# A change to a kernel

A Trainium2 kernel in raw Bass. Each change is traced through the code before it is run; then its result is given, and at the end why.

## The inputs

From the reference program:

~~~python
kernel_name = 'mk_seq_preln_d1_jaxref_r4_0b0ce3'
~~~

The reference program's inputs, by name, type and shape:

~~~text
L0_attn_x: float32 [4, 2048, 256]
L0_attn_splat_centers: float32 [16, 16, 16]
L0_attn_splat_deltas: float32 [16, 16, 16]
L0_attn_splat_log_scales: float32 [16, 16]
L0_attn_splat_log_amplitudes: float32 [16, 16]
L0_attn_movement_scale: float32 []
L0_attn_temperature: float32 []
L0_attn_qkv_w: float32 [768, 256]
L0_attn_out_w: float32 [256, 256]
L0_ffn_W_r: float32 [256, 256]
L0_ffn_W_k: float32 [256, 256]
L0_ffn_W_v: float32 [256, 256]
L0_ffn_mu_r: float32 [256]
L0_ffn_mu_k: float32 [256]
~~~

## The kernel

This version passes the check below. Parts that the changes do not touch are left out, as marked.

~~~python
from contextlib import ExitStack
import itertools
import concourse.bass as bass
from concourse import mybir
ALU = mybir.AluOpType
ACT = mybir.ActivationFunctionType
AX = mybir.AxisListType
F32 = mybir.dt.float32
F32R = mybir.dt.float32r
I32 = mybir.dt.int32
P = 128
S = 16
HEADS = 4
CHUNK = 512
NB = 4
NC = 4
KT = 16
SLICES = 8
TT = 4
HALVES = 2
STAGES = 4
UNITS = NB * STAGES * NC
TICKS = UNITS * KT
RING = 3
PROB_SLOTS = 4
# ... lines 26 to 35 left out
SHIFT_ROW = TERMS * S
ROWS = SHIFT_ROW + 1
PREP_STEPS = ("k0", "q0", "value0", "dist_k0", "dist_q0", "k1", "q1", "value1", "dist_k1", "dist_q1")
LATE_STEPS = ("k1", "q1", "dist_k1", "dist_q1")
FFN_STEPS = ("out0", "out1", "turn0", "turn1", "r0", "r1", "k0", "k1", "v0", "v1")
FFN_AFTER = {"out1": (("out0", 0),), "turn0": (("out1", 4),), "turn1": (("turn0", 0),), "r0": (("turn1", 4),), "r1": (("r0", 0),),
             "k0": (("r1", 0),), "k1": (("k0", 0),), "v0": (("k1", 2),), "v1": (("v0", 0),)}
# ... lines 43 to 57 left out
EVENT_TICKS = TICKS + 24
# ... lines 59 to 61 left out
FIRST = ("turn00", "turn01", "k0", "q0", "value00", "value01", "turn10", "turn11", "k1", "value10", "value11",
         "q1", "dist_k0", "dist_q0", "turn20", "turn21", "k2", "dist_k1", "dist_q1", "q2", "value20", "value21",
         "turn30", "turn31", "k3", "dist_k2", "dist_q2", "q3", "value30", "value31", "dist_k3", "dist_q3")
FIRST_NO = {name: n for n, name in enumerate(FIRST)}
FIRST_PARTS = 8
FIRST_EXPS = 4
# ... lines 68 to 73 stand in the diff
        for s in range(STAGES):
            if b == NB - 1 and s >= 2:
                continue
            order += [(b, s, i) for i in range(NC)]
    for i in range(NC):
        order += [(NB - 1, 2, i), (NB - 1, 3, i)]
    return order
UNIT = unit_order()
UNIT_OF = {which: u for u, which in enumerate(UNIT)}
FIRST_UNIT = {(b, s): min(UNIT_OF[b, s, i] for i in range(NC)) for b in range(NB) for s in range(STAGES)}
FINAL_UNIT = {(b, s): max(UNIT_OF[b, s, i] for i in range(NC)) for b in range(NB) for s in range(STAGES)}
def name_of(gap):
    return 3 * (gap // 2) if gap % 2 else 3 * (gap // 2) - 1
GAPS = 2 * (TICKS - 1) // 3 + 2
def max_gap(u):
    gap = 0
    while name_of(gap) < KT * (u - 1) + 4:
        gap += 2
    return gap
def steps_of(task):
    if task == LAST_BUT:
# ... lines 95 to 100 left out
def crosses_unit(gap):
    return {KT - 1: 1, 0: -1}.get((3 * (gap // 2) - 1) % KT, 0)
def rate_of(gap):
    tick = name_of(gap)
# ... lines 105 to 109 left out
def lay_side_work():
# ... lines 111 to 115 left out
    def done(task, name):
        return name not in left[task]
    def after(task, name, ticks=0):
# ... lines 119 to 140 left out
        return max(after(task, of, ticks) for of, ticks in FFN_AFTER[name])
# ... lines 142 to 155 left out
    credit, pair, spent = 0.0, 0.0, 0.0
    for gap in range(2, GAPS):
        tick = name_of(gap)
# ... lines 159 to 188 left out
PIECES_AT, SPAN, STEP_NO, PREPS, FFNS = lay_side_work()
# ... lines 190 to 195 left out
def end(task, name):
    return SPAN[task, name][1]
# ... lines 198 to 221 left out
    for tick, item in placed:
# ... lines 223 to 229 left out
def stage_tick(b, s):
    before = (b, s - 2) if s >= 2 else (b - 1, s + 2)
    tick = KT * (FINAL_UNIT[before] + 1) + 2 if before in FINAL_UNIT else KT + 4
    if b or s >= 2:
        tick = max([tick] + [split_tick(*weighed(b, s, i), 1) + 4 for i in range(NC)])
    if b:
        tick = max(tick, end(("prep", b, NC - 1), "value1") + 3)
    last = KT * FIRST_UNIT[b, s] - 12
    tick = next((t for t in range(tick, last) if not any(t <= begin(task, "out0") - 5 < t + 9 for task in FFNS)), tick)
    assert tick < KT * FIRST_UNIT[b, s] - 10, (b, s, tick)
# ... lines 240 to 245 left out
def queries_tick(u):
    b, s, i = UNIT[u]
    tick = max_tick(b, s) if u == FIRST_UNIT[b, s] else KT * (u - 1) + 1
    which = weighed(b, s, i)
    if which:
        tick = max(tick, split_tick(*which, 1) + 3)
    assert tick < KT * u - 5, (u, tick)
    return tick
LATER_STAGES = sorted([which for which in FIRST_UNIT if which != (0, 0)], key=FIRST_UNIT.get)
STAGE_NO = {which: n for n, which in enumerate(sorted(FIRST_UNIT, key=FIRST_UNIT.get))}
STAGE_AT = beside((part_tick(b, s, i), (b, s, i)) for b, s in LATER_STAGES for i in range(NC))
# ... lines 257 to 262 stand in the diff
def norm_tick(task):
    return max(begin(task, "k0") - 5, 1)
def x_tick(task):
    n = NORMED.index(task)
    return max(begin(task, "k0") - 24, norm_tick(NORMED[n - 1]) + 2 if n else 0)
# ... lines 268 to 275 left out
V_AT = beside((end(task, "value1") + 2, task) for task in NORMED)
FFN_AT = beside((begin(task, "out0") - 5, task) for task in FFNS)
FFN_LN_AT = beside((end(task, "out1") + (1, 1, 2, 3)[part], (task, part)) for task in FFNS for part in range(4))
MIX_AT = beside((later(end(task, "turn1") + (1, 1, 2, 3)[part]), (task, part)) for task in FFNS if task != LAST_BUT for part in range(4))
GATE_AT = beside((gap_of(end(task, name)), (task, name)) for task in FFNS if task != LAST_BUT for name in ("r0", "r1"))
DONE_AT = beside((end(task, "v1") + 1, task) for task in FFNS if task != LAST_BUT)
# ... lines 282 to 286 left out
    for task, name, part in PIECES_AT.get(name_of(gap), ()):
# ... lines 288 to 298 left out
def values_in(gap):
    m, odd = divmod(gap, 2)
# ... lines 301 to 306 left out
        self.before, self.steps = before, 0
# ... lines 308 to 312 left out
def preln_block(nc, x, x_columns, qkv_wT, out_wT, r_wT, k_wT, v_wT, cen_hds, del_hds, cen_hsd, del_hsd,
                log_scales, log_amps, movement, temperature, mu_r, mu_k, ident_in, headmask_in, out):
    D = x.shape[2]
    T = x.shape[1]
    assert x.shape == (NB, NC * CHUNK, HALVES * P)
    with ExitStack() as ctx:
        def sb(name, shape, dt=F32):
            return ctx.enter_context(nc.sbuf_tensor(name, shape, dt))
        def sem(name):
            return ctx.enter_context(nc.semaphore(name))
        wqkv = sb("wqkv", [P, HALVES, 3 * D])
        wout = sb("wout", [P, HALVES, D])
        wout_last = sb("wout_last", [P, 2, D])
        wr = sb("wr", [P, HALVES, D])
        wk = sb("wk", [P, HALVES, D])
        wv = sb("wv", [P, HALVES, D])
# ... lines 329 to 341 left out
        mu = sb("mu", [P, 2, HALVES])
# ... lines 343 to 350 left out
        o_raw = sb("o_raw", [P, 2, CHUNK])
        den_all = sb("den_all", [P, CHUNK])
# ... lines 353 to 363 left out
        attn = sb("attn", [P, HALVES, CHUNK])
        x_ffn = sb("x_ffn", [P, 2, TT, D])
        h_ffn = sb("h_ffn", [P, TT, D])
        h2_t = sb("h2_t", [P, HALVES, 1 + CHUNK])
        mixed_r = sb("mixed_r", [P, HALVES, CHUNK])
        mixed_k = sb("mixed_k", [P, HALVES, CHUNK])
        tmp = sb("tmp", [P, 2, CHUNK])
        k_act = sb("k_act", [P, HALVES, CHUNK])
        gate_in = sb("gate_in", [P, TT, D])
        gate = sb("gate", [P, TT, D])
# ... lines 374 to 383 left out
        ps_scores = ctx.enter_context(nc.psum_tensor("ps_scores", [P, RING, 2, CHUNK], F32))
        ps_pv = ctx.enter_context(nc.psum_tensor("ps_pv", [P, CHUNK], F32))
        ps_step = ctx.enter_context(nc.psum_tensor("ps_step", [P, CHUNK], F32))
        banks = [ps_scores[:, n // 2, n % 2, :] for n in range(6)] + [ps_pv[:, :], ps_step[:, :]]
# ... lines 388 to 398 left out
        v_kept = nc.dram_tensor("v_kept", [NB, STAGES, T, HEADS * S], F32, kind="Internal").ap()
        attn_kept = nc.dram_tensor("attn_kept", [NB, D, T], F32, kind="Internal").ap()
# ... lines 401 to 424 left out
        step_mm = sem("step_mm")
        step_free = sem("step_free")
# ... lines 427 to 440 left out
        pv_done = sem("pv_done")
        pv_free = sem("pv_free")
        den_spread = sem("den_spread")
        den_inverted = sem("den_inverted")
        scaled = sem("scaled")
        attn_stored = [sem("attn_stored_even"), sem("attn_stored_odd")]
        attn_loaded = sem("attn_loaded")
# ... lines 448 to 451 left out
        finished = sem("finished")
        out_stored = sem("out_stored")
        last_mm = sem("last_mm")
        last_copied = sem("last_copied")
# ... lines 456 to 462 stand in the diff
        max_free = sem("max_free")
        max_stored = sem("max_stored")
        MIX = 9
        MAX_TILES = KT * (HEADS * NC + 1)
        MAX_FREED = KT * (HEADS * (NC + 1) + 1)
# ... lines 468 to 470 left out
        ATTN = 16 * 4
# ... lines 472 to 485 left out
        def x_rows_of(what, b, i):
            return what[b, i * CHUNK:(i + 1) * CHUNK, :].rearrange("(n p) d -> p n d", p=P)
        last_tmp = [tmp[:, 0, :], tmp[:, 1, :], qk[:, 0, :], qk[:, 1, :]]
        block = ctx.enter_context(nc.Block())
        @block.sync
        def _(sp):
            def store_parts(b, i, half, before):
                rows = slice(half * P, (half + 1) * P)
                at = slice(i * CHUNK, (i + 1) * CHUNK)
# ... lines 495 to 501 left out
            def store_v(b, i, of, stored):
                for s in range(STAGES):
                    rows = v_kept[b, s, i * CHUNK:(i + 1) * CHUNK, :].rearrange("(n p) e -> p n e", p=P)
                    sp.dma_start(out=rows, in_=of[:, :, HEADS * S * s:HEADS * S * (s + 1)]).then_inc(stored, 16)
            def aug_rows(dram, b, s, at, e):
                half, odd = s // 2, s % 2
                rows = dram[b, half * P:(half + 1) * P, :, at]
# ... lines 509 to 513 left out
            def load_q(u, loaded):
                b, s, i = UNIT[u]
                at = slice(i * CHUNK, (i + 1) * CHUNK)
# ... lines 517 to 522 left out
            def load_v(b, s, first, count):
                odd = s % 2
                rows = v_kept[b, s, first * P:(first + count) * P, :].rearrange("(n p) e -> p n e", p=P)
                to = vals[:, odd, first:first + count, S * odd:S * odd + S, :].rearrange("p n d c -> p n (d c)")
# ... lines 527 to 531 left out
            def max_pass(b, s, u):
                sp.wait_ge(k_loaded[s % 2], LOADS_K * NC * stage_count(b, s))
                stage = STAGE_NO[b, s]
                half, odd = s // 2, s % 2
# ... lines 536 to 557 left out
            for e in range(2):
                rows = k_aug[64 * e + SHIFT_ROW:64 * e + ROWS, :, :, :].rearrange("p a b t -> p (a b t)").bitcast(F32)
# ... lines 560 to 564 left out
            for which in range(2):
                for c in range(HEADS):
                    rows = slice(32 * c + S * which, 32 * c + S * which + S)
                    sp.dma_start(out=wout_last[rows, which, :], in_=out_wT[P + rows.start:P + rows.stop, :]).then_inc(ffn_weights_loaded, 16)
            for i in range(NC + 1):
# ... lines 570 to 575 left out
                if i:
# ... lines 577 to 581 left out
                    sp.wait_ge(first_v_stored[(i - 1) % 2], 16 * STAGES * ((i + 1) // 2))
# ... lines 583 to 593 left out
            def store_attn(u):
                b, s, i = UNIT[u]
                half, odd = s // 2, s % 2
                sp.wait_ge(scaled, u + 1)
                for c in range(HEADS):
                    row = half * P + 32 * c + S * odd
                    sp.dma_start(out=attn_kept[b, row:row + S, i * CHUNK:(i + 1) * CHUNK],
                                 in_=o_raw[32 * c + S * odd:32 * c + S * odd + S, u % 2, :]).then_inc(attn_stored[u % 2], 16)
            for tick in range(EVENT_TICKS):
                for task in X_AT.get(tick, ()):
                    sp.wait_ge(prep_ln, ln_before(task))
                    b, i = task[1:]
                    at = slice(i * CHUNK, (i + 1) * CHUNK)
                    sp.dma_start(out=x_prep[:, :, :], in_=x[b, at, :].rearrange("(p n) d -> p n d", n=TT)).then_inc(x_loaded, 16)
                    if NORM_NO[task] == 1:
                        sp.wait_ge(first_mm, FIRST_NO["turn01"] + 1)
                    else:
                        before = (NORMED[NORM_NO[task] - 3], "value1") if NORM_NO[task] > 2 else (PREPS[0], "q1")
# ... lines 612 to 618 stand in the diff
                    sp.wait_ge(step_free, STEP_NO[task, "value1"] + 1)
                    store_v(*task[1:], v_rows, v_stored)
                for b, s, i in STAGE_AT.get(tick, ()):
                    before = (b, s - 2) if s >= 2 else (b - 1, s + 2)
                    sp.wait_ge(parts_stored, stored_count(b, s, NC - 1) if b or s >= 2 else PARTS * FIRST_PARTS)
                    if b:
                        sp.wait_ge(v_stored, 16 * STAGES * NC * b)
                    if before in FINAL_UNIT:
                        sp.wait_ge(scores_ready, 2 * KT * (FINAL_UNIT[before] + 1))
                        sp.wait_ge(pv_done, FINAL_UNIT[before] + 1)
                    load_k(b, s, slice(i * CHUNK, (i + 1) * CHUNK))
# ... lines 630 to 633 left out
                for u in QUERIES_AT.get(tick, ()):
                    b, s, i = UNIT[u]
                    sp.wait_ge(parts_stored, stored_count(b, s, i))
                    if u >= 2:
                        sp.wait_ge(scores_ready, 2 * KT * (u - 1))
                    load_q(u, q_loaded[u % 2])
                for task in FFN_AT.get(tick, ()):
                    n = FFN_NO[task]
                    b, i = task[1:]
                    if n >= 2:
                        sp.wait_ge(finished, n - 1)
                    sp.dma_start(out=x_ffn[:, n % 2, :, :], in_=x_rows_of(x, b, i)).then_inc(x_ffn_loaded[n % 2], 16)
                    done = max(UNIT_OF[b, s, i] for s in range(STAGES))
                    for odd in range(2):
                        sp.wait_ge(attn_stored[odd], ATTN * ((done - odd) // 2 + 1))
                    if n:
                        sp.wait_ge(step_mm, STEP_NO[FFNS[n - 1], "out1"] + 1)
                    sp.dma_start(out=attn[:, :, :], in_=attn_kept[b, :, i * CHUNK:(i + 1) * CHUNK].rearrange("(a p) t -> p a t", p=P)
                                 ).then_inc(attn_loaded, 16)
                for task in STATS_OUT_AT.get(tick, ()):
                    sp.wait_ge(prep_ln, ln_before(task) + STAT_STEPS)
                    sp.dma_start(out=norm_rows.rearrange("w (p n) -> p w n", n=TT), in_=norm[:, :, :]).then_inc(norm_stored, 16)
# ... lines 656 to 682 stand in the diff
                u, kt, pair = g // (2 * KT), g % (2 * KT) // 2, g % 2
                b, s, _ = UNIT[u]
                if g % (2 * KT) == 0:
                    pe.wait_ge(q_loaded[u % 2], LOADS_Q * (u // 2 + 1))
                    if u and u == FIRST_UNIT[b, s]:
# ... lines 688 to 690 left out
                for e in range(2):
                    rows = slice(64 * e, 64 * e + ROWS)
                    mm = pe.matmul(ps_scores[:, g % RING, e, :], k_aug[rows, s % 2, pair, kt * P:(kt + 1) * P],
                                   q_aug[rows, u % 2, pair, :], start=True, stop=True)
                mm.then_inc(scores_ready, 1)
            def values(tick, slices):
                u, kt = tick // KT, tick % KT
                b, s, _ = UNIT[u]
                at = slice(slices[0] * CHUNK // SLICES, (slices[-1] + 1) * CHUNK // SLICES)
                if slices[0] == 0:
                    pe.wait_ge(probs_ready, 2 * tick + 2)
                if kt == 0 and slices[0] == 0:
                    if u:
                        pe.wait_ge(pv_free, u)
# ... lines 705 to 709 left out
                for c in range(HEADS):
                    mm = pe.matmul(ps_pv[32 * c:32 * c + 32, at], vals[:, s % 2, kt, :, c], probs[:, tick % PROB_SLOTS, c, at],
                                   start=(kt == 0), stop=(kt == KT - 1))
                if kt == KT - 1:
                    mm.then_inc(pv_done, 1)
            def turn(src, half, bank):
                for n in range(TT):
                    mm = pe.transpose(bank[:, n * P:(n + 1) * P], src[:, n, half * P:(half + 1) * P], ident[:, :])
                return mm
            def rows_out(lhs, w, n, cols, bank):
                at = n % 2 * D
                for half in range(HALVES):
                    mm = pe.matmul(bank[:, at:at + D], lhs[:, half, n * P:(n + 1) * P], w[:, half, cols:cols + D],
                                   start=(half == 0), stop=(half == HALVES - 1))
                return mm
# ... lines 725 to 730 left out
            def quarters(out, lhs, rhs, start, stop):
                for c in range(4):
                    mm = pe.matmul(out[32 * c:32 * c + 32, :], lhs[:, 32 * c:32 * c + 32], rhs, start=start, stop=stop)
# ... lines 734 to 736 left out
            def rows_in_quarters(lhs, w, pair, first, last, cols):
                n, half, at = columns_of(first, last)
                rows = (2 * pair + n) * P
                return quarters(ps_step[:, n * D + at.start:n * D + at.stop], lhs[:, half, rows:rows + P],
                                w[:, half, cols + at.start:cols + at.stop], first == 0, last == 7)
            def columns_in_quarters(w, cols, rhs, first, last):
                n, half, at = columns_of(first, last)
                at = slice(n * D + at.start, n * D + at.stop)
                return quarters(ps_step[:, at], w[:, half, cols:cols + P], rhs[:, half, at], first == 0, last == 7)
            def distances_in_quarters(side, index, first, last):
                at = slice(first * P, (last + 1) * P)
                for c in range(4):
                    mm = pe.matmul(ps_step[32 * c:32 * c + 32, at], packed_w[:, index, 32 * c:32 * c + 32],
                                   packed[:, side, c // 2, at], start=True, stop=True)
                return mm
            def prep_piece(task, name, first, last):
# ... lines 753 to 756 left out
                index = int(name[-1])
                if kind == "prep" and name == "k0" and first == 0:
                    pe.wait_ge(prep_ln, ln_before(task) + NORM_STEPS)
                if name.startswith("value"):
                    mm = rows_in_quarters(src, wqkv, index, first, last, 2 * D)
                elif name.startswith("dist"):
# ... lines 763 to 767 left out
                    mm = distances_in_quarters(side, index, first, last)
                else:
                    cols = (0 if name[0] == "q" else D) + index * P
                    mm = columns_in_quarters(wqkv, cols, src, first, last)
                if last == pieces_of(name) - 1:
                    mm.then_inc(step_mm, 1)
            def ffn_product(name, part, bank):
                index = int(name[-1])
# ... lines 776 to 784 left out
            def ffn_piece(task, name, first, last):
# ... lines 786 to 800 left out
                index = int(name[-1])
                if name.startswith("turn"):
                    mm = turn(h_ffn, index, ps_step[:, :])
                elif name.startswith("out"):
                    mm = rows_in_quarters(attn, wout, index, first, last, 0)
                elif name.startswith("r"):
                    mm = rows_in_quarters(mixed_r, wr, index, first, last, 0)
                elif name.startswith("k"):
                    mm = columns_in_quarters(wk, index * P, mixed_k, first, last)
                else:
                    mm = rows_in_quarters(k_act, wv, index, first, last, 0)
                if last == pieces_of(name) - 1:
                    mm.then_inc(step_mm, 1)
            def max_pass(b, s, u, gap):
# ... lines 815 to 818 left out
                with pe.Fori(0, KT) as qt:
                    pe.wait_ge(max_free, MAX_FREED * stage + (HEADS * (NC + 1) + 1) * qt + 1)
                    pe.wait_ge(max_q_loaded, 32 * (KT * stage + qt + 1) + again)
                    for c in range(HEADS):
                        rows = slice(64 * (c % 2), 64 * (c % 2) + SHIFT_ROW)
# ... lines 824 to 852 left out
            def first_project(which, i):
# ... lines 854 to 856 left out
                for half in range(HALVES):
                    mm = columns_out(wqkv, D if which == "k" else 0, first_t[i][:, half, :], half, bank)
                mm.then_inc(first_mm, 1)
            def first_values(i):
                for pair in range(2):
                    bank = first_bank(f"value{i}{pair}")
                    for n in range(2):
                        mm = rows_out(first_t[i], wqkv, 2 * pair + n, 2 * D, bank)
# ... lines 865 to 885 left out
            for half in range(HALVES):
                mm = pe.matmul(ps_setup[0:1, half * P:(half + 1) * P], bound[:, half:half + 1], ident[:, :],
# ... lines 888 to 914 left out
            for gap in range(GAPS):
# ... lines 916 to 918 left out
                for g in range(3 * gap, min(3 * gap + 3, 2 * TICKS)):
# ... lines 920 to 934 left out
            n = FFN_NO[LAST]
            def closing(name, bank):
                for part in range(1 if name.startswith("turn") else 2):
                    mm = ffn_product(name, part, banks[bank])
                mm.then_inc(last_mm, 1)
# ... lines 940 to 949 stand in the diff
                    mm = pe.matmul(banks[t][:, 0:D], o_raw[:, (UNITS - 1) % 2, t * P:(t + 1) * P], wout_last[:, 1, :],
# ... lines 951 to 964 stand in the diff
            closing("turn1", 5)
            pe.wait_ge(last_evicted, 2)
# ... lines 967 to 983 stand in the diff
                           (params[:, 0:1], movement.broadcast_to([P, 1])), (inv_var[:, :], log_scales),
                           (cen_t[:, :, :], cen_hds.rearrange("(a p) s -> p a s", p=P)),
                           (del_t[:, :, :], del_hds.rearrange("(a p) s -> p a s", p=P)),
                           (cen_n[:, :, :], cen_hsd.rearrange("(a p) s -> p a s", p=P)),
                           (del_n[:, :, :], del_hsd.rearrange("(a p) s -> p a s", p=P)),
                           (mu[:, 0, :], mu_r), (mu[:, 1, :], mu_k)):
                act.dma_start(out=to, in_=of).then_inc(consts_loaded, 16)
# ... lines 991 to 995 left out
            def copy(name, to, func=ACT.Copy):
                bank = banks[FIRST_NO[name] % 8]
                act.wait_ge(first_mm, FIRST_NO[name] + 1)
                act.activation(to, bank if len(to.shape) == 2 else bank.rearrange("p (n d) -> p n d", d=D), func).then_inc(first_copied, 1)
# ... lines 1000 to 1008 left out
            def first_values(i):
                if i >= 2:
                    act.wait_ge(first_v_stored[i % 2], 16 * STAGES * (i // 2))
                for pair in range(2):
                    copy(f"value{i}{pair}", first_v[i % 2][:, 2 * pair:2 * pair + 2, :])
            def first_weights(i):
                act.wait_ge(first_summed, 2 * (i + 1))
                act.activation(weight[:, :, :], weight[:, :, :], ACT.Exp, scale=inv_var[:, 0:1]).then_inc(weighted, 1)
# ... lines 1017 to 1041 left out
            for gap in range(GAPS):
                for g in range(3 * gap, min(3 * gap + 3, 2 * TICKS)):
                    exponentials(g)
                for task, name in GATE_AT.get(gap, ()):
                    two = slice(2 * int(name[1]), 2 * int(name[1]) + 2)
                    act.wait_ge(step_mm, STEP_NO[task, name] + 1)
                    act.activation(gate[:, two, :], ps_step[:, :].rearrange("p (n d) -> p n d", d=D), ACT.Tanh, scale=0.5).then_inc(step_free, 1)
                for task, half, side in WEIGH_AT.get(gap, ()):
                    act.wait_ge(step_free, STEP_NO[task, f"dist_{'kq'[side]}{half}"] + 1)
                    act.activation(weight[:, side, :], weight[:, side, :], ACT.Exp, scale=inv_var[:, half:half + 1]).then_inc(weighted, 1)
            def last_turned(first):
                for half in range(HALVES):
                    act.wait_ge(last_mm, first + half)
                    act.activation(h2_t[:, half, 1:1 + CHUNK], banks[4 + half], ACT.Copy).then_inc(last_copied, 1)
            def last_old(which):
# ... lines 1057 to 1066 stand in the diff
            before = FFNS[FFN_NO[LAST_BUT] - 1]
            act.wait_ge(last_mixed, 1)
            last_turned(1)
# ... lines 1070 to 1089 stand in the diff
            for pair, bank in ((0, 4), (1, 5)):
                act.wait_ge(last_mm, 15 + pair)
                last_gate(pair, bank)
        @block.gpsimd
        def _(pool):
            pool.memset(wout_last[:, :, :], 0.0).then_inc(zeros_set, 1)
            pool.wait_ge(zeros_set, 1)
            for odd in range(2):
                pool.memset(vals[:, odd, :, S * (1 - odd):S * (2 - odd), :], 1.0).then_inc(zeros_set, 1)
                pool.wait_ge(zeros_set, odd + 2)
            pool.memset(packed_w[:, :, :], 0.0).then_inc(packed_set, 1)
            for tick in range(TICKS):
                for task, name in EVICT_AT.get(tick, ()):
                    if (task, name) in SQUARE_NO:
                        side = int(name[0] == "q")
                        pool.wait_ge(step_free, STEP_NO[task, name] + 1)
# ... lines 1106 to 1109 left out
                        for c in range(4):
                            b, a = divmod(c, 2)
                            of = qk[32 * c:32 * c + 32, side, :]
                            pool.tensor_tensor(packed[64 * a + 32:64 * a + 64, side, b, :], of, of, ALU.mult).then_inc(squared, 1)
                            pool.wait_ge(squared, 4 * SQUARE_NO[task, name] + c + 1)
                    if task[0] == "ffn" and name in ("k0", "k1"):
                        half = int(name[1])
# ... lines 1117 to 1129 stand in the diff
        def _(v):
            def newton(ln_v, ln_y, ln_a, steps_sem, n, rounds):
                for _ in range(rounds):
                    v.wait_ge(steps_sem, n.total())
                    v.tensor_tensor(ln_a, ln_y, ln_y, ALU.mult).then_inc(steps_sem, n.step())
                    v.wait_ge(steps_sem, n.total())
                    v.scalar_tensor_tensor(out=ln_a, in0=ln_a, scalar=-0.5, in1=ln_v, op0=ALU.mult, op1=ALU.mult).then_inc(steps_sem, n.step())
                    v.wait_ge(steps_sem, n.total())
                    v.scalar_tensor_tensor(out=ln_y, in0=ln_a, scalar=1.5, in1=ln_y, op0=ALU.add, op1=ALU.mult).then_inc(steps_sem, n.step())
            def rsqrt_seed(moments, ln_v, ln_y, ln_a, steps_sem, n):
                v.wait_ge(steps_sem, n.total())
                v.tensor_scalar(ln_v, moments[:, :, 1], LN_EPS, None, ALU.add).then_inc(steps_sem, n.step())
# ... lines 1142 to 1144 left out
                v.tensor_scalar(ln_y.bitcast(I32), ln_a.bitcast(I32), -1.0, float(RSQRT_SEED), ALU.mult, ALU.add
                                ).then_inc(steps_sem, n.step())
            def layernorm(kind, nth, xin, h, steps_sem, part):
                stats, moments, ln_v, ln_y, ln_a = ln_tiles[kind]
                base = LN_STEPS * nth
# ... lines 1150 to 1199 left out
            def first_layernorms(chunks, loaded, steps_sem):
                tiles = [(i, t) for i in chunks for t in range(TT)]
                at = slice(TT * (chunks[0] - 1), TT * (chunks[-1] - 1) + TT)
# ... lines 1203 to 1239 left out
            def sum_squares(dst, bank, half):
                return v.tensor_scalar(dst, bank, cen_sq[:, half:half + 1], 0.0, ALU.add, ALU.max)
            def first_sum(name, slot):
                v.wait_ge(first_mm, FIRST_NO[name] + 1)
                sum_squares(weight[:, slot, :], banks[FIRST_NO[name] % 8], 0).then_inc(first_summed, 1)
            def evict_prep(task, name):
                v.wait_ge(step_mm, STEP_NO[task, name] + 1)
                bank = ps_step[:, :]
                index = int(name[-1])
                if name.startswith("value"):
                    if index == 0:
                        if NORM_NO[task] == 1:
                            v.wait_ge(first_v_stored[0], 16 * STAGES * NC // 2)
                        else:
                            v.wait_ge(v_stored, 16 * STAGES * (NORM_NO[task] - 1))
                    v.tensor_copy(v_rows[:, 2 * index:2 * index + 2, :], bank.rearrange("p (n d) -> p n d", d=D)).then_inc(step_free, 1)
                elif name.startswith("dist"):
                    side = int(name[5] == "q")
                    if name[5] == "k":
                        v.wait_ge(split_steps, 2 * PARTS_BEFORE[task, index])
                    sum_squares(weight[:, side, :], bank, index).then_inc(step_free, 1)
                else:
                    v.tensor_copy(qk[:, int(name[0] == "q"), :], bank).then_inc(step_free, 1)
            def relu(half, bank):
                return v.tensor_scalar(k_act[:, half, :], bank, 0.0, None, ALU.max)
            def relu_squared(half, bank, nth):
# ... lines 1266 to 1274 stand in the diff
                                              op0=ALU.mult, op1=ALU.add)
            def evict_ffn(task, name):
                n = FFN_NO[task]
                if name == "out0":
                    v.wait_ge(x_ffn_loaded[n % 2], 16 * (n // 2 + 1))
                v.wait_ge(step_mm, STEP_NO[task, name] + 1)
                index = int(name[-1])
                bank = ps_step[:, :]
                if name.startswith("out"):
                    rows = x_ffn[:, n % 2, 2 * index:2 * index + 2, :]
                    v.tensor_tensor(rows, bank.rearrange("p (n d) -> p n d", d=D), rows, ALU.add).then_inc(step_free, 1)
                elif name.startswith("turn"):
                    if index == 0:
                        v.wait_ge(mix_steps, MIX * n)
                        carry(task).then_inc(mix_steps, 1)
                        v.wait_ge(mix_steps, MIX * n + 1)
                    v.tensor_copy(h2_t[:, index, 1:1 + CHUNK], bank).then_inc(step_free, 1)
                elif name.startswith("k"):
                    relu(index, bank).then_inc(step_free, 1)
                elif name.startswith("v"):
# ... lines 1295 to 1301 stand in the diff
                return v.tensor_copy(h2_t[:, :, 0:1], h2_t[:, :, CHUNK:CHUNK + 1])
            def mixed(part, old):
                which, half = divmod(part, 2)
                return v.scalar_tensor_tensor(out=(mixed_r, mixed_k)[which][:, half, :], in0=h2_t[:, half, 1:1 + CHUNK],
                                              scalar=mu[:, which, half:half + 1], in1=old, op0=ALU.mult, op1=ALU.add)
            def mix(task, part):
                n = Count(MIX * FFN_NO[task] + 1 + 2 * part)
                which, half = divmod(part, 2)
                v.wait_ge(step_free, STEP_NO[task, "turn1"] + 1)
                v.wait_ge(mix_steps, n.total())
                v.tensor_scalar(tmp[:, part % 2, :], h2_t[:, half, 0:CHUNK], one_minus_mu[:, which, half:half + 1], None,
                                ALU.mult).then_inc(mix_steps, n.step())
                v.wait_ge(mix_steps, n.total())
                mixed(part, tmp[:, part % 2, :]).then_inc(mix_steps, n.step())
            def take(u):
                v.wait_ge(pv_done, u + 1)
                if u >= 2:
                    v.wait_ge(attn_stored[u % 2], ATTN * (u // 2))
                v.tensor_copy(o_raw[:, u % 2, :], ps_pv[:, :]).then_inc(pv_free, 1)
            def spread(u):
                v.wait_ge(pv_free, u + 1)
                if u:
                    v.wait_ge(scaled, u)
                v.transpose(den_all[:, :], o_raw[:, u % 2, :]).then_inc(den_spread, 1)
            def invert(u):
                one = 0 if UNIT[u][1] % 2 else S
                v.wait_ge(den_spread, u + 1)
                v.reciprocal(den_columns[:, :], den_all[:, one:CHUNK:32]).then_inc(den_inverted, 1)
            def replicate(u, at):
                blocks = slice(at.start // 32, at.stop // 32)
                columns = den_columns[:, blocks].unsqueeze(2).broadcast_to([P, blocks.stop - blocks.start, 32])
                return v.transpose(den_all[:, at].rearrange("p (n t) -> p n t", t=32), columns)
# ... lines 1334 to 1393 left out
            for half in range(HALVES):
                v.tensor_scalar(shift[:, half, :], bound[:, half:half + 1].broadcast_to([P, CHUNK]), -1.0, None,
                                ALU.mult).then_inc(setup_dve, n.step())
# ... lines 1397 to 1402 left out
            assert n.steps == SETUP_STEPS, n.steps
# ... lines 1404 to 1412 left out
            for half in range(HALVES):
                for c in range(4):
                    heads, a = slice(32 * c, 32 * c + 32), c % 2
# ... lines 1416 to 1420 left out
            for tick in range(EVENT_TICKS):
                for stage in MAX_AT.get(tick, ()):
                    with v.If(unsafe == 1):
                        max_pass(*stage, FIRST_UNIT[stage])
                for task, name in EVICT_AT.get(tick, ()):
                    if task[0] != "ffn":
# ... lines 1427 to 1433 stand in the diff
                for u in LEAVE_AT.get(tick - 1, ()):
                    invert(u)
                    v.wait_ge(den_inverted, INVERT_STEPS * u + 1)
                    replicate(u, slice(0, CHUNK)).then_inc(den_inverted, 1)
                for u in LEAVE_AT.get(tick - LEFT_TICKS + 1, ()):
                    v.wait_ge(den_inverted, INVERT_STEPS * (u + 1))
                    v.tensor_tensor(o_raw[:, u % 2, :], o_raw[:, u % 2, :], den_all[:, :], ALU.mult).then_inc(scaled, 1)
                for task, part in MIX_AT.get(tick, ()):
                    mix(task, part)
                for task in DONE_AT.get(tick, ()):
                    n = FFN_NO[task]
                    v.wait_ge(step_free, STEP_NO[task, "v1"] + 1)
                    finish(n, slice(0, TT)).then_inc(finished, 1)
# ... lines 1447 to 1450 left out
                for task, part in FFN_LN_AT.get(tick, ()):
                    n = FFN_NO[task]
                    if part == 0:
                        v.wait_ge(step_free, STEP_NO[task, "out1"] + 1)
                    layernorm("ffn", n, x_ffn[:, n % 2, :, :], h_ffn, ffn_ln, part)
                for task, half, side in SPLIT_AT.get(tick, ()):
                    late_split(task, half, side)
            n = FFN_NO[LAST]
            v.wait_ge(mix_steps, MIX * (n - 1))
# ... lines 1460 to 1473 stand in the diff
                rows = x_ffn[:, n % 2, 2 * pair:2 * pair + 2, :]
                v.tensor_tensor(rows, ps_scores[:, pair, :, 0:D], rows, ALU.add).then_inc(last_evicted, 1)
# ... lines 1476 to 1504 stand in the diff
SETUP_SHIFT = 22
SETUP_STEPS = 24
def kernel(L0_attn_x, L0_attn_splat_centers, L0_attn_splat_deltas, L0_attn_splat_log_scales,
           L0_attn_splat_log_amplitudes, L0_attn_movement_scale, L0_attn_temperature, L0_attn_qkv_w,
# ... lines 1509 to 1521 left out
    def by_stage(w):
        v = np.asarray(w)[2 * heads * hd:].reshape(HALVES, HEADS, 2, hd, -1)
# ... lines 1524 to 1553 left out
~~~

## The check

Each version is built for the chip and then run in the instruction-level simulator with its race detector on. The run must end, and the outputs must be finite and agree with the reference within bounds. A version can fail by a data race, a semaphore race, a deadlock, NaN or inf, wrong values, a read of memory that it has not written, or a refusal by the build. The simulator fills memory that was never written with NaN and refuses most reads of bytes that still belong to an earlier tile.

## Change 1, to the kernel above

~~~diff
--- before.py
+++ after.py
@@ -68,6 +68,7 @@
 WARM = 22
 LAST_BUT = ("ffn", NB - 1, NC - 2)
 LAST = ("ffn", NB - 1, NC - 1)
+LAST_ROWS = (slice(0, 2), slice(2, 3), slice(3, 4))
 def unit_order():
     order = []
     for b in range(NB):
@@ -257,6 +258,7 @@
 MAX_AT = beside((max_tick(b, s), (b, s)) for b, s in LATER_STAGES)
 QUERIES_AT = beside((queries_tick(u), u) for u in range(1, UNITS))
 LEAVE_AT = beside((KT * (u + 1) + 1, u) for u in range(UNITS - 1))
+LAST_ATTN_AT = end(LAST_BUT, "out1") + 1
 EVICT_AT = beside((last, which) for which, (first, last) in SPAN.items())
 def later(tick):
     return tick + 1 if tick % KT == KT - 2 else tick
@@ -456,7 +458,6 @@
         last_mixed = sem("last_mixed")
         last_evicted = sem("last_evicted")
         last_relu = sem("last_relu")
-        last_added = sem("last_added")
         last_squared = sem("last_squared")
         max_q_loaded = sem("max_q_loaded")
         max_mm = sem("max_mm")
@@ -612,7 +613,8 @@
                         sp.wait_ge(step_mm, STEP_NO[before] + 1)
                     sp.dma_start(out=normed_t[NORM_NO[task] % 2], in_=x_columns[b, :, at].rearrange("(a p) t -> p a t", p=P)).then_inc(columns_loaded, 16)
                 for u in LEAVE_AT.get(tick - LEFT_TICKS, ()):
-                    store_attn(u)
+                    if UNIT[u] != (LAST[1], STAGES - 2, LAST[2]):
+                        store_attn(u)
                 for task, half in PARTS_AT.get(tick, ()):
                     store_parts(task[1], task[2], half, PARTS_BEFORE[task, half])
                 for task in V_AT.get(tick, ()):
@@ -656,27 +658,26 @@
                 for task in STATS_IN_AT.get(tick, ()):
                     sp.wait_ge(norm_stored, 16 * NORM_NO[task])
                     sp.dma_start(out=spread_norm, in_=norm_rows.unsqueeze(0).broadcast_to([P, 2, CHUNK])).then_inc(norm_loaded, 16)
+                if tick == LAST_ATTN_AT:
+                    for odd in range(2):
+                        done = UNIT_OF[LAST[1], odd, LAST[2]]
+                        sp.wait_ge(attn_stored[done % 2], ATTN * (done // 2 + 1))
+                    sp.wait_ge(step_mm, STEP_NO[LAST_BUT, "out1"] + 1)
+                    sp.dma_start(out=attn[:, 0, :], in_=attn_kept[LAST[1], 0:P, LAST[2] * CHUNK:(LAST[2] + 1) * CHUNK]
+                                 ).then_inc(attn_loaded, 16)
                 for task in DONE_AT.get(tick - 1, ()):
                     sp.wait_ge(finished, FFN_NO[task] + 1)
                     sp.dma_start(out=x_rows_of(out, *task[1:]), in_=gate_in[:, :, :]).then_inc(out_stored, 16)
             n = FFN_NO[LAST]
             b, i = LAST[1:]
-            at = slice(i * CHUNK, (i + 1) * CHUNK)
             sp.wait_ge(finished, n - 1)
             sp.dma_start(out=x_ffn[:, n % 2, :, :], in_=x_rows_of(x, b, i)).then_inc(x_ffn_loaded[n % 2], 16)
-            for odd in range(2):
-                sp.wait_ge(attn_stored[odd], ATTN * ((UNITS - 2 - odd) // 2 + 1))
-            sp.wait_ge(step_mm, STEP_NO[LAST_BUT, "out1"] + 1)
-            sp.dma_start(out=attn[:, 0, :], in_=attn_kept[b, 0:P, at]).then_inc(attn_loaded, 16)
-            for c in range(HEADS):
-                sp.dma_start(out=attn[32 * c:32 * c + S, 1, :], in_=attn_kept[b, P + 32 * c:P + 32 * c + S, at]).then_inc(attn_loaded, 16)
             sp.wait_ge(finished, n)
             sp.dma_start(out=x_rows_of(out, *LAST_BUT[1:]), in_=gate_in[:, :, :]).then_inc(out_stored, 16)
-            for pair in range(2):
-                sp.wait_ge(finished, n + pair + 1)
-                two = slice(2 * pair, 2 * pair + 2)
-                sp.dma_start(out=x_rows_of(out, b, i)[:, two, :], in_=gate_in[:, two, :]).then_inc(out_stored, 16)
-            sp.wait_ge(out_stored, 16 * (n + 2))
+            for part, rows in enumerate(LAST_ROWS):
+                sp.wait_ge(finished, n + part + 1)
+                sp.dma_start(out=x_rows_of(out, b, i)[:, rows, :], in_=gate_in[:, rows, :]).then_inc(out_stored, 16)
+            sp.wait_ge(out_stored, 16 * (n + len(LAST_ROWS)))
         @block.tensor
         def _(pe):
             def scores(g):
@@ -940,10 +941,13 @@
             pe.wait_ge(ffn_ln, LN_STEPS * n)
             closing("turn0", 4)
             closing("turn1", 5)
-            pe.wait_ge(attn_loaded, 16 * n + 16 * (1 + HEADS))
+            assert UNIT[UNITS - 2:] == [(LAST[1], STAGES - 2, LAST[2]), (LAST[1], STAGES - 1, LAST[2])]
+            pe.wait_ge(attn_loaded, 16 * (n + 1))
+            pe.wait_ge(scaled, UNITS - 1)
             for t in range(TT):
-                pe.matmul(banks[t][:, 0:D], attn[:, 0, t * P:(t + 1) * P], wout[:, 0, :], start=True, stop=False)
-                pe.matmul(banks[t][:, 0:D], attn[:, 1, t * P:(t + 1) * P], wout_last[:, 0, :], start=False, stop=False)
+                at = slice(t * P, (t + 1) * P)
+                pe.matmul(banks[t][:, 0:D], attn[:, 0, at], wout[:, 0, :], start=True, stop=False)
+                pe.matmul(banks[t][:, 0:D], o_raw[:, (UNITS - 2) % 2, at], wout_last[:, 0, :], start=False, stop=False)
             for pair in range(2):
                 pe.wait_ge(scaled, UNITS + pair)
                 for t in (2 * pair, 2 * pair + 1):
@@ -951,14 +955,13 @@
                                    start=False, stop=True)
                 mm.then_inc(last_mm, 1)
             pe.wait_ge(step_free, SIDE_STEPS)
-            pe.wait_ge(pv_free, UNITS)
-            pe.wait_ge(last_added, 2)
-            closing("r0", 7)
-            closing("r1", 6)
+            pe.wait_ge(last_mixed, 3)
+            closing("k0", 7)
+            closing("k1", 6)
             pe.wait_ge(last_evicted, 1)
-            pe.wait_ge(last_added, 4)
-            closing("k0", 0)
-            closing("k1", 1)
+            pe.wait_ge(last_mixed, 5)
+            closing("r0", 0)
+            closing("r1", 1)
             pe.wait_ge(last_copied, 2)
             pe.wait_ge(ffn_ln, LN_STEPS * (n + 1))
             closing("turn0", 4)
@@ -967,17 +970,20 @@
             pe.wait_ge(last_squared, 2)
             closing("v0", 2)
             closing("v1", 3)
-            pe.wait_ge(last_copied, 12)
-            pe.wait_ge(last_mixed, 4)
+            pe.wait_ge(last_copied, 8)
+            pe.wait_ge(last_mixed, 8)
             closing("k0", 7)
             closing("k1", 6)
-            pe.wait_ge(last_copied, 16)
-            pe.wait_ge(last_mixed, 6)
+            pe.wait_ge(last_copied, 12)
+            pe.wait_ge(last_mixed, 10)
             closing("r0", 4)
             closing("r1", 5)
+            pe.wait_ge(last_copied, 10)
             pe.wait_ge(last_evicted, 6)
-            closing("v0", 0)
-            closing("v1", 1)
+            for rows in LAST_ROWS:
+                for t in range(rows.start, rows.stop):
+                    mm = rows_out(k_act, wv, t, 0, banks[t // 2])
+                mm.then_inc(last_mm, 1)
         @block.scalar
         def _(act):
             for to, of in ((headmask[:, :], headmask_in), (amp[:, :], log_amps), (params[:, 1:2], temperature.broadcast_to([P, 1])),
@@ -1057,10 +1063,6 @@
                 for half in range(HALVES):
                     act.activation(last_tmp[2 * which + half], h2_t[:, half, 0:CHUNK], ACT.Copy,
                                    scale=one_minus_mu[:, which, half:half + 1]).then_inc(last_copied, 1)
-            def last_new(which, to):
-                for half in range(HALVES):
-                    act.activation(to[:, half, :], h2_t[:, half, 1:1 + CHUNK], ACT.Copy,
-                                   scale=mu[:, which, half:half + 1]).then_inc(last_copied, 1)
             def last_gate(pair, bank):
                 act.activation(gate[:, 2 * pair:2 * pair + 2, :], banks[bank].rearrange("p (n d) -> p n d", d=D), ACT.Tanh,
                                scale=0.5).then_inc(last_copied, 1)
@@ -1070,20 +1072,17 @@
             act.wait_ge(last_copied, 2)
             act.wait_ge(mix_steps, MIX * FFN_NO[LAST_BUT])
             act.wait_ge(step_mm, max(STEP_NO[before, name] for name in ("k1", "v1")) + 1)
+            last_old(1)
             last_old(0)
-            last_new(0, mixed_r)
-            last_old(1)
-            last_new(1, mixed_k)
-            for pair, bank in ((0, 7), (1, 6)):
-                act.wait_ge(last_mm, 5 + pair)
-                last_gate(pair, bank)
-            for half in range(HALVES):
-                act.wait_ge(last_mm, 7 + half)
-                act.activation(k_act[:, half, :], banks[half], ACT.Relu).then_inc(last_copied, 1)
-            act.wait_ge(last_mixed, 2)
+            for half, bank in ((0, 7), (1, 6)):
+                act.wait_ge(last_mm, 5 + half)
+                act.activation(k_act[:, half, :], banks[bank], ACT.Relu).then_inc(last_copied, 1)
+            for pair in range(2):
+                act.wait_ge(last_mm, 7 + pair)
+                last_gate(pair, pair)
+            act.wait_ge(last_mixed, 6)
             last_turned(9)
-            act.wait_ge(last_copied, 16)
-            act.wait_ge(last_added, 4)
+            act.wait_ge(last_copied, 12)
             last_old(1)
             last_old(0)
             act.wait_ge(last_evicted, 4)
@@ -1117,13 +1116,8 @@
                         pool.wait_ge(step_free, STEP_NO[task, name] + 1)
                         pool.tensor_tensor(k_act[:, half, :], k_act[:, half, :], k_act[:, half, :], ALU.mult).then_inc(k_squared, 1)
                         pool.wait_ge(k_squared, 2 * FFN_NO[task] + half + 1)
-            for which, to in ((0, mixed_r), (1, mixed_k)):
-                for half in range(HALVES):
-                    pool.wait_ge(last_copied, 5 + 4 * which + half)
-                    pool.tensor_tensor(to[:, half, :], to[:, half, :], last_tmp[2 * which + half], ALU.add).then_inc(last_added, 1)
-                    pool.wait_ge(last_added, 2 * which + half + 1)
             for half in range(HALVES):
-                pool.wait_ge(last_copied, 13 + half)
+                pool.wait_ge(last_copied, 7 + half)
                 pool.tensor_tensor(k_act[:, half, :], k_act[:, half, :], k_act[:, half, :], ALU.mult).then_inc(last_squared, 1)
                 pool.wait_ge(last_squared, half + 1)
         @block.vector
@@ -1266,9 +1260,8 @@
                 relu(half, bank).then_inc(last_relu, 1)
                 v.wait_ge(last_relu, nth)
                 return v.tensor_tensor(k_act[:, half, :], k_act[:, half, :], k_act[:, half, :], ALU.mult)
-            def gated(pair, bank):
-                two = slice(2 * pair, 2 * pair + 2)
-                return v.scalar_tensor_tensor(out=gate_in[:, two, :], in0=gate[:, two, :], scalar=1.0,
+            def gated(rows, bank):
+                return v.scalar_tensor_tensor(out=gate_in[:, rows, :], in0=gate[:, rows, :], scalar=1.0,
                                               in1=bank.rearrange("p (n d) -> p n d", d=D), op0=ALU.add, op1=ALU.mult)
             def finish(n, two):
                 return v.scalar_tensor_tensor(out=gate_in[:, two, :], in0=gate_in[:, two, :], scalar=0.5, in1=x_ffn[:, n % 2, two, :],
@@ -1295,7 +1288,7 @@
                     v.wait_ge(step_free, STEP_NO[task, "r1"] + 1)
                     if n and index == 0:
                         v.wait_ge(out_stored, 16 * n)
-                    gated(index, bank).then_inc(step_free, 1)
+                    gated(slice(2 * index, 2 * index + 2), bank).then_inc(step_free, 1)
             def carry(task):
                 if task[2] == 0:
                     return v.memset(h2_t[:, :, 0:1], 0.0)
@@ -1427,7 +1420,7 @@
                         evict_prep(task, name)
                     elif name not in ("r0", "r1"):
                         evict_ffn(task, name)
-                if tick < TICKS and tick % KT == KT - 1:
+                if tick < TICKS - 1 and tick % KT == KT - 1:
                     take(tick // KT)
                 for u in LEAVE_AT.get(tick, ()):
                     spread(u)
@@ -1460,14 +1453,21 @@
             carry(LAST_BUT).then_inc(last_mixed, 1)
             u = UNITS - 1
             last_o = o_raw[:, u % 2, :]
-            spread(u)
+            v.wait_ge(pv_done, UNITS)
+            v.wait_ge(scaled, u)
+            v.transpose(den_all[:, :], ps_pv[:, :]).then_inc(den_spread, 1)
             invert(u)
             v.wait_ge(den_inverted, INVERT_STEPS * u + 1)
             for pair in range(2):
+                replicate(u, slice(pair * CHUNK // 2, (pair + 1) * CHUNK // 2)).then_inc(den_inverted, 1)
+            v.wait_ge(attn_stored[u % 2], ATTN * (u // 2))
+            for pair in range(2):
                 at = slice(pair * CHUNK // 2, (pair + 1) * CHUNK // 2)
-                replicate(u, at).then_inc(den_inverted, 1)
                 v.wait_ge(den_inverted, INVERT_STEPS * u + 2 + pair)
-                v.tensor_tensor(last_o[:, at], last_o[:, at], den_all[:, at], ALU.mult).then_inc(scaled, 1)
+                v.tensor_tensor(last_o[:, at], ps_pv[:, at], den_all[:, at], ALU.mult).then_inc(scaled, 1)
+            for nth, part in enumerate((2, 3, 0, 1)):
+                v.wait_ge(last_copied, 3 + nth)
+                mixed(part, last_tmp[part]).then_inc(last_mixed, 1)
             v.wait_ge(x_ffn_loaded[n % 2], 16 * (n // 2 + 1))
             for pair in range(2):
                 v.wait_ge(last_mm, 3 + pair)
@@ -1476,29 +1476,30 @@
             v.wait_ge(last_evicted, 2)
             for part in range(4):
                 layernorm("ffn", n, x_ffn[:, n % 2, :, :], h_ffn, ffn_ln, part)
-            v.wait_ge(last_copied, 10)
+            v.wait_ge(last_mixed, 5)
             carry(LAST).then_inc(last_mixed, 1)
             v.wait_ge(last_mm, 8)
             for nth, part in enumerate((2, 3, 0, 1)):
-                v.wait_ge(last_copied, 17 + nth)
+                v.wait_ge(last_copied, 13 + nth)
                 mixed(part, last_tmp[part]).then_inc(last_mixed, 1)
-            v.wait_ge(last_copied, 12)
+            v.wait_ge(last_copied, 10)
             v.wait_ge(out_stored, 16 * (n - 1))
             for pair, bank in ((0, 2), (1, 3)):
                 v.wait_ge(last_mm, 11 + pair)
-                gated(pair, banks[bank]).then_inc(last_evicted, 1)
+                gated(slice(2 * pair, 2 * pair + 2), banks[bank]).then_inc(last_evicted, 1)
             v.wait_ge(last_evicted, 4)
             finish(n - 1, slice(0, TT)).then_inc(finished, 1)
             for half, bank in ((0, 7), (1, 6)):
                 v.wait_ge(last_mm, 13 + half)
                 relu_squared(half, banks[bank], half + 1).then_inc(last_evicted, 1)
             v.wait_ge(out_stored, 16 * n)
-            for pair, bank in ((0, 0), (1, 1)):
-                v.wait_ge(last_copied, 21 + pair)
-                v.wait_ge(last_mm, 17 + pair)
-                gated(pair, banks[bank]).then_inc(last_evicted, 1)
-                v.wait_ge(last_evicted, 7 + pair)
-                finish(n, slice(2 * pair, 2 * pair + 2)).then_inc(finished, 1)
+            for part, rows in enumerate(LAST_ROWS):
+                v.wait_ge(last_copied, 17 + rows.start // 2)
+                v.wait_ge(last_mm, 17 + part)
+                cols = slice(rows.start % 2 * D, rows.start % 2 * D + (rows.stop - rows.start) * D)
+                gated(rows, banks[rows.start // 2][:, cols]).then_inc(last_evicted, 1)
+                v.wait_ge(last_evicted, 7 + part)
+                finish(n, rows).then_inc(finished, 1)
 N_CONSTS = 11
 SETUP_AMP = 10
 SETUP_BOUND = 17
~~~

### Trace

1. The diff, hunk by hunk.
- `LAST_ROWS`: row tiles 0:2, 2:3, 3:4. `LAST_ATTN_AT`: a new tick.
- `last_added` removed.
- SP: skips `store_attn` of unit (3,2,3); loads `attn[:,0,:]` at `LAST_ATTN_AT`; drops the `attn[:,1]` loads; three final stores, final wait `16*(n+3)`.
- PE: reads `o_raw[:, (UNITS-2)%2]` directly; k goes to banks 7/6, r to banks 0/1; new `last_mixed` and `last_copied` counts; final v product in three parts on `banks[t//2]`.
- ACT: `last_new` removed; Relu from banks 7/6, gates from 0/1.
- Pool: adds removed; squares wait on `last_copied` 7, 8.
- DVE: `gated` takes rows; `take(63)` dropped; transpose and scale read `ps_pv`; mixes moved to DVE; three final parts.

2. Numbers. UNITS = 64, TICKS = 1024. The order ends (3,2,3) = unit 62, (3,3,3) = unit 63. Units (3,0,3) and (3,1,3) are 51 and 55. With 16 ffn tasks n = 15. `banks[6]` is `ps_pv`, `banks[7]` is `ps_step`, banks 0 to 5 are `ps_scores`.

3. Does a wait on `attn_stored` still need unit 62? The new load waits for done = 51 and 55, both odd: `ATTN*26` and `ATTN*28`, reached by odd stores. `FFN_AT` for `LAST_BUT` has done = 61: even `ATTN*31` (units 0..60), odd `ATTN*31` (units 1..61). DVE's new wait is `attn_stored[1] >= ATTN*31`, which covers unit 61's store before `last_o` is overwritten. `take(62)` needs `ATTN*31` even, units 0..60. No printed wait needs the skipped store.

4. `attn_loaded`. The old wait `16*n + 16*5` implies n single loads before; the new count is 16*15 + 16 = 256 = `16*(n+1)`. The overwrite of `attn[:,0]` sits behind `step_mm` for `LAST_BUT` "out1". Whether `LAST_ATTN_AT` lies inside `EVENT_TICKS` depends on left-out lines. PE's read of `o_raw[:,0]` follows `scaled >= 63`, the scaling of unit 62, and `take(62)` wrote all 128 partitions.

5. Semaphore numbering after the change.
- `last_mm`: 1-2 turns, 3-4 out pairs, 5-6 k (banks 7, 6), 7-8 r (0, 1), 9-10 turns, 11-12 v (2, 3), 13-14 k (7, 6), 15-16 r (4, 5), 17-19 final parts.
- `last_copied`: 1-2 turned, 3-4 `last_old(1)`, 5-6 `last_old(0)`, 7-8 Relu, 9-10 gates, 11-12 turned, 13-16 old, 17-18 gates.
- `last_mixed`: 1 carry, 2-5 parts 2,3,0,1, 6 carry, 7-10.
- `last_evicted`: 1-2 adds, 3-4 gated, 5-6 relu_squared, 7-9.

Each new wait matches: DVE `3+nth` pairs part 2,3,0,1 with copies 3..6; PE k waits `last_mixed` 3 and 8, r waits 5 and 10; Pool waits 7, 8; final `17 + rows.start//2` gives 17, 18, 18. `finished` and `out_stored` end at n+3 and 16*(n+3): 14 loop stores, one for `LAST_BUT`, three parts, 18 in all.

6. Bank 6 without `pv_free`. `pe.wait_ge(pv_free, UNITS)` went with `take(63)`. DVE now reads `ps_pv` in the transpose and the two scalings; PE writes it in `closing("k1", 6)`. PE waited `scaled >= UNITS + pair`, 64 and 65, earlier in its stream. Those are the scalings, which follow the transpose through `den_spread` and `den_inverted`. The overwrite is ordered. The wait `v.wait_ge(pv_done, UNITS)`: `values` increments whenever kt == 15, and the lines that choose `slices` are left out.

7. New operands. `v.tensor_tensor(last_o, ps_pv, den_all)` has one PSUM input; the Trainium skill, "PSUM — Partial Sum Buffer", allows VectorE at most one. `v.transpose` from PSUM stays open as a possible build matter.

8. Other bank reuse. r into banks 0/1 waits `last_evicted >= 1`: pair 0 reads `ps_scores[:,0,:,0:D]`, banks 0 and 1, so that suffices. Second k into 7/6 waits `last_copied >= 8`, ACT's Relu reads. Final v into 0/1 waits `last_copied >= 10`, ACT's gate reads. v into 2/3 follows `ffn_ln`, and `pe.wait_ge(last_evicted, 2)` is printed. These hold.

9. SBUF reuse. ACT's second `last_turned` waits `last_mixed >= 6`, after the carry, which waits 5. That also covers the second `last_old` overwriting `last_tmp`. DVE's second mixes wait `last_mm >= 8`, after PE read `mixed_k` and `mixed_r`. `relu_squared` overwrites `k_act` after `last_mm >= 13`, later than v at 11-12. ACT's last gates follow `last_evicted >= 4`. No cycle appears: DVE's mixes need copies 3..6, which need only `last_mm` 1-2 and the first carry.

10. The final product, by hand. `rows_out` writes `bank[:, at:at+D]` with `at = n % 2 * D`, D = 256.
- Part 0: t = 0, 1 into bank 0, columns 0:256 and 256:512; `last_mm` 17.
- Part 1: t = 2 into `banks[1]`, columns 0:256; `last_mm` 18.
- Part 2: t = 3 into `banks[1]`, columns 256:512; `last_mm` 19.

DVE part 1 has rows 2:3, `cols` = 0:256, waits `last_mm >= 18` and reads `banks[1][:, 0:256]`. Part 2 waits 19 and reads 256:512. The values each read names are complete.

11. Is DVE's part 1 read ordered against PE's part 2 write? PE has no wait inside `for rows in LAST_ROWS`; its last waits are `last_copied >= 10` and `last_evicted >= 6`, before the loop. DVE's part 1 waits are `last_copied >= 18` (tied to `last_mm` 16) and `last_mm >= 18`; nothing names 19. The read increments `last_evicted` to 8, which PE never waits on. Both touch bank 1, all 128 partitions, at disjoint columns. The Trainium skill, "PSUM — Partial Sum Buffer", states that two engines on one bank and quadrant collide even at disjoint columns, and that PSUM must be guarded by bank, not by address. The old code read bank 1 only after the whole `closing("v1", 1)`. This is an unordered TensorE write against a VectorE read in one bank.

12. How likely is real overlap? DVE first does `gated` and `finish` of part 0, while PE needs only two more matmuls for t = 3, so the write often ends first in time. The semaphores still give no ordering on any schedule, and the check counts a PSUM bank conflict that nothing orders.

13. Weighing. Counts agree, no deadlock shows, and values are addressed correctly. The open item, the transpose from PSUM, has no printed rule against it. The missing order on bank 1 is present in the synchronisation on every schedule and ranks first. A pass would require the detector to track bytes or actual timing only. The forecast is a data race, as a PSUM bank conflict between the t = 3 matmuls and `gated` of rows 2:3.

Verdict before the run: it fails with a data race (chance of passing: 27 in 100).

### Result

The version failed with a data race.

~~~text
PsumBankConflict: PSUM bank conflict (core 0): DVE READ(ps_scores) and the earlier PE WRITE(ps_scores) both use PSUM bank 1, partitions 0-31, and nothing orders them: the earlier instruction is PE instruction #13673 and engine DVE is only synchronized with PE instructions through #13671.
Prior Instruction I-22823 :  PE Matmult out=[dt.float32@ps_scores_set+768:[[3072, 128], [1, 256]]] in=[dt.float32@wv_set+256:[[512, 128], [1, 256]], dt.float32@k_act_set+896:[[1024, 128], [1, 128]]] start_tensor_calc=False stop_tensor_calc=True tile_size=(128, 128) tile_position=(0, 0)  update:S[last_mm]++1
Current Instruction I-33324 : DVE TensorScalarPtr wait:S[last_mm]>=18 out=[dt.float32@gate_in_set+512:[[1024, 128], [1, 256]]] in=[dt.float32@gate_set+512:[[1024, 128], [1, 256]], 1, dt.float32@ps_scores_set+512:[[3072, 128], [1, 256]]] op0=AluOpType.add reverse0=False op1=AluOpType.mult reverse1=False apply_transpose=False is_tensor_scalar_addr=False is_scalar_tensor_tensor=True is_tensor_tensor_scan=False negate_second_output=False  update:S[last_evicted]++1
~~~

## Trying a fix

Step 11 found it: PE #13673, the t = 3 product, writes bank 1 at columns 256:512, while DVE's `last_mm >= 18` read of 0:256 is ordered only through #13671. Giving each part its own bank supplies the separation without a stall between the parts.

~~~diff
--- before.py
+++ after.py
@@ -981,7 +981,7 @@
             pe.wait_ge(last_copied, 10)
             pe.wait_ge(last_evicted, 6)
-            for rows in LAST_ROWS:
+            for part, rows in enumerate(LAST_ROWS):
                 for t in range(rows.start, rows.stop):
-                    mm = rows_out(k_act, wv, t, 0, banks[t // 2])
+                    mm = rows_out(k_act, wv, t, 0, banks[part])
                 mm.then_inc(last_mm, 1)
         @block.scalar
@@ -1498,5 +1498,5 @@
                 v.wait_ge(last_mm, 17 + part)
                 cols = slice(rows.start % 2 * D, rows.start % 2 * D + (rows.stop - rows.start) * D)
-                gated(rows, banks[rows.start // 2][:, cols]).then_inc(last_evicted, 1)
+                gated(rows, banks[part][:, cols]).then_inc(last_evicted, 1)
                 v.wait_ge(last_evicted, 7 + part)
                 finish(n, rows).then_inc(finished, 1)
~~~

Parts 0, 1 and 2 now use banks 0, 1 and 2, so no read shares a bank with a later product. Bank 2 is free: its last reader raises `last_evicted` to 3, and PE waits for 6. Row 3 keeps columns 256:512 on both sides, and no count changes. The remaining risk is wrong values or a later fault that the stopped run could not show; it looks small. Chance of passing: 92 in 100.

The patched version passed the check.

The run confirms that the patched version passes the check, which covers the order of accesses and the output values; it was not run on a chip. The patch cures the fault, because no bank that DVE reads is written by a later part. It keeps the three parts and their stores and adds no wait; it gives up only bank 2, which was free by then.

## Why change 1 failed

The deciding rule is in the Trainium skill, "PSUM — Partial Sum Buffer": the guard goes by bank and quadrant, and disjoint columns do not help. Before the change, one increment after the whole `closing("v1", 1)` covered bank 1. A chip would be harmed whenever the two accesses overlap, with a collision error and wrong reads; how often they overlap was not measured.

The trace in hindsight. Step 11 decided it, with step 10's columns; both hold.

Step 2's n = 15 rests on left-out lines, and step 4 inferred the count of earlier loads from the old wait. Step 4's tick range and step 6's `pv_done` count also rested on left-out lines.

The patched version differs from the failing one only in the bank choice on PE and DVE. Its pass therefore settles those doubts for the check, and shows that the build and simulator accept step 7's `v.transpose` from `ps_pv`. Step 13's doubt is settled too: the detector judged by bank and by semaphore order, not by bytes. No second fault showed.

To carry over. When a product is split into smaller parts with one increment each, check that no later part's matmuls write a PSUM bank and quadrant, even at other columns, that another engine may read after an earlier part's increment, unless a wait orders the two accesses.
